# A change to a kernel

A Trainium2 kernel in raw Bass. Each change is traced through the code before it is run; then its result is given, and at the end why.

## The inputs

From the reference program:

~~~python
kernel_name = 'mk_lm_tower_d1_tok_ids512_r4_6e5a39'
~~~

The reference program's inputs, by name, type and shape:

~~~text
x: int32 [2, 1024]
mask_BS_i1_0: int32 [2, 1024]
itok_BS_0_999: int32 [2, 1024]
itok_BS_0_63: int32 [2, 1024]
mask_BS_i0_1: int32 [2, 1024]
mask_BS_b0_1: bool [2, 1024]
L0_tok_emb: float32 [128, 192]
L0_tok_Wq: float32 [2, 192, 192]
L0_tok_bq: float32 [2, 192]
L0_tok_Wk: float32 [2, 192, 192]
L0_tok_bk: float32 [2, 192]
L0_tok_Wv: float32 [2, 192, 192]
L0_tok_bv: float32 [2, 192]
L0_tok_Wo: float32 [2, 192, 192]
L0_tok_bo: float32 [2, 192]
L0_tok_W1: float32 [2, 768, 192]
L0_tok_b1: float32 [2, 768]
L0_tok_W2: float32 [2, 192, 768]
L0_tok_b2: float32 [2, 192]
L0_tok_g1: float32 [2, 192]
L0_tok_beta1: float32 [2, 192]
L0_tok_g2: float32 [2, 192]
L0_tok_beta2: float32 [2, 192]
L0_tok_gf: float32 [192]
L0_tok_betaf: float32 [192]
L0_tok_Wc: float32 [128, 192]
L0_tok_bc: float32 [128]
L0_attn_decay_logit: float32 [128]
L0_attn_W_out: float32 [128, 128]
L0_attn_b_out: float32 [128]
L0_attn_conv_w: float32 [128, 1, 5]
L0_attn_conv_b: float32 [128]
L0_attn_ln1_g: float32 [128]
L0_attn_ln1_b: float32 [128]
L0_attn_ln2_g: float32 [128]
L0_attn_ln2_b: float32 [128]
L0_attn_W1: float32 [256, 128]
L0_attn_b1: float32 [256]
L0_attn_W2: float32 [128, 256]
L0_attn_b2: float32 [128]
L0_ffn_Wg: float32 [128, 8]
L0_ffn_bg: float32 [8]
L0_ffn_W1: float32 [8, 128, 512]
L0_ffn_b1: float32 [8, 512]
L0_ffn_W2: float32 [8, 512, 128]
L0_ffn_b2: float32 [8, 128]
~~~

## The kernel

This version passes the check below. Parts that the changes do not touch are left out, as marked.

~~~python
from contextlib import ExitStack
import numpy as np
import concourse.bass as bass
from concourse import mybir
ALU = mybir.AluOpType
ACT = mybir.ActivationFunctionType
AX = mybir.AxisListType
F32 = mybir.dt.float32
BF16 = mybir.dt.bfloat16
F16 = mybir.dt.float16
I32 = mybir.dt.int32
U8 = mybir.dt.uint8
P = 128
B, T = 2, 1024
NB = T // P
CH = 512
NC = T // CH
BPC = CH // P
L, D, H, FF = 2, 192, 12, 768
DH = D // H
DLO, DHI = D // 2, D // 2
DM = 128
HID = 256
KC = 5
E, EH = 8, 512
EPS = 1e-5
BAND_OUT = -1e9
KB_HI, KB_LO = -9984.0, -16.0
HI, MID = 0, DH
Q_HI, Q_MID, Q_LO = 2 * DH, 4 * DH, 5 * DH
K_HI, K_MID, K_LO = 4 * DH, 2 * DH, 3 * DH
HG = 8
PARTS = 4
TURNS = (0, 2, 3)
NPIECE = 96
R_BIAS = 96
R_FULL = 98
R_MAX = 100
K_NAT = 100
K_ALL = 103
VW = 3 * DH + 1
HH = H // 2
LEAD = 24
PV_LAG = 4
NT = (B * T + E * (P - 1)) // P
REGION = B * T + P
ROWS = E * REGION
RW = 2 * DM + 2
NO_TOKEN = float(1 << 30)
XBUF, WBUF, OBUF = 8, 3, 4
WB = EH + EH // P + DM
NN = B * NB
BPQ = 4
QT = NN // BPQ
DEPTH = 13
RT_BASE = 0
RT_STARTS = RT_BASE + E
RT_TILE = RT_STARTS + B * NB
RT_E = RT_TILE + NT
RT_TOKEN = RT_E + E
RT_PREFER = RT_TOKEN + NN
RT_WIDTH = RT_PREFER + E
SHARE = 6
RING = 6
GW = HH * VW
T0 = 320
U = NB * H
ORDER = (1, 2, 3, 0, 4, 5, 6, 7)
ROW = U - LEAD
def block_of(i):
    return ORDER[i] if i < NB else i - NB
def window(n):
    return [m for m in (n - 1, n, n + 1) if 0 <= m < NB]
def program(nc, x, xcol, pad, emb, wqkv, wo, w1, w2, lnr, lnl, lnf, wc, ident, band, cols, decay, convw, wout, bo2, owner,
            ln12, aw1, ab1, aw2, ab2, wg, bg, mwb, mw2, mb2, route, earlier, qrows, krows, out):
    with ExitStack() as ctx:
        def sb(name, shape, dt):
            return ctx.enter_context(nc.sbuf_tensor(name, shape, dt))
        def sem(name):
            return ctx.enter_context(nc.semaphore(name))
        ps = [ctx.enter_context(nc.psum_tensor(f"bank{i}", [P, CH], F32)) for i in range(8)]
# ... lines 82 to 156 left out
        before = sb("before", [P, P], BF16)
# ... lines 158 to 166 left out
        with ExitStack() as layers:
            def lsb(name, shape, dt):
                return layers.enter_context(nc.sbuf_tensor(name, shape, dt))
            stack = lsb("stack", [P, 2 * H, T], BF16)
            p32 = lsb("p32", [P, RING, 3 * P], F32)
            p1 = lsb("p1", [P, RING, 3 * P], F16)
            p2 = lsb("p2", [P, RING, 3 * P], F16)
# ... lines 174 to 201 left out
        xs = nc.dram_tensor("xs", [ROWS, RW], F32, kind="Internal").ap()
# ... lines 203 to 233 left out
        dve_own = sem("dve_own")
# ... lines 235 to 263 left out
        sg_mm = sem("sg_mm")
# ... lines 265 to 275 left out
        t_mm = sem("t_mm")
        exp_done = sem("exp_done")
        p1_cast = sem("p1_cast")
        p2_pool = sem("p2_pool")
        p2_dve = sem("p2_dve")
        pv_mm = sem("pv_mm")
        comb = sem("comb")
        at_mm = sem("at_mm")
        at_copied = sem("at_copied")
# ... lines 285 to 340 left out
        per_layer = [
            (1, (f_mm, f_max, f_norm, ft_mm, f1_ready, f2_ready, og_mm, og_ready, oc_mm, oc_copied, v0_mm, v0_ready, glob_ready,
                 wq_ready)),
            (2, (f_exp,)),
            (NB, (qk_mm, v_mm, qk_hi, qk_rest, qk_mid, qk_lo, qk_again, v_hi, v_rest, v_mid, v_lo, sg_mm, mt_mm, m_hi, m_rest,
                  m_mid, m_lo, eg_rest, et_mm, et_copied, dg_ready, eg_ready, at_mm, at_copied, ev_dve)),
            (2 * NB, (ev_act, comb, y_mm, y_stats, y_rstd, resid_ready, z_ready)),
            (3 * NB, (tr_mm,)),
            (U, (nat_mm, max_done, t_mm, exp_done, pv_mm)),
            (U - U // SHARE, (p2_pool,)),
            (U // SHARE, (p1_cast, p2_dve)),
            (2 * (FF // P), (h_mm, h_relu)),
            (48 * NB // 2, m_in),
        ]
        START = {s.num: [n * q for q in range(B * L + 1)] for n, group in per_layer for s in group}
        for s in (z_mm, ln_out):
            START[s.num] = [NB * (q // L) * (2 * L - 1) + 2 * NB * (q % L) for q in range(B * L + 1)]
        class Link:
            def __init__(self, eng, own):
                self.eng, self.own, self.count = eng, own, 0
            def link(self, ins):
                self.count += 1
                ins.then_inc(self.own, 1)
                self.eng.wait_ge(self.own, self.count)
            def mark(self, ins):
                self.count += 1
                ins.then_inc(self.own, 1)
                return self.count
        def blk(n, k=1):
            return slice(n * P, (n + k) * P)
        def nat_bank(v):
            return ps[6 + v % 2] if v < LEAD else ps[v % 2]
        def early_step(j, part):
            return -LEAD + PARTS * (j - 3) + part if j >= 3 else None
        def half(b):
            return slice(b * HH, (b + 1) * HH)
# ... lines 377 to 385 left out
        def _(sp):
            rnd = 0
            def at(s, k, q=None):
                return START[s.num][rnd if q is None else q] + k
            def load_qkv(l):
                w = wqkv[bass.ds(l, 1), :, :].rearrange("o k n -> (o k) n")
                sp.dma_start(wqa[:, :], w[0:DLO, :]).then_inc(wqkv_in, 16)
                sp.dma_start(wqb[0:DHI + 1, :], w[DLO:D + 1, :]).then_inc(wqkv_in, 16)
            def load_rest(l):
                o = wo[bass.ds(l, 1), :, :].rearrange("o k n -> (o k) n")
                a = w1[bass.ds(l, 1), :, :].rearrange("o k n -> (o k) n")
                b = w2[bass.ds(l, 1), :, :].rearrange("o k n -> (o k) n")
                r = lnr[bass.ds(l, 1), :, :].to_broadcast([P, 5, D])
                g = lnl[bass.ds(l, 1), :, :].rearrange("o k n -> (o k) n")
                for dst, src in ((woa[:, :], o[0:DLO, :]), (wob[0:DHI + 1, :], o[DLO:D + 1, :]),
                                 (w1a[:, :], a[0:DLO, :]), (w1b[0:DHI + 1, :], a[DLO:D + 1, :]),
                                 (w2s[:, :, :], b.rearrange("(j p) n -> p j n", p=P)),
                                 (lnrow[:, :, :], r),
                                 (lna[:, :], g[0:DLO, :]), (lnb[0:DHI, :], g[DLO:D, :])):
                    sp.dma_start(dst, src).then_inc(wrest_in, 16)
            def load_ids(b):
                sp.dma_start(idsi, x[b:b + 1, :].to_broadcast([P, T])).then_inc(ids_in, 16)
            def load_rows(b):
                sp.dma_start(padu[:, :], pad[b:b + 1, :]).then_inc(pad_in, 16)
                sp.dma_start(idt[:, :], xcol[bass.ds(b, 1), :, :].rearrange("o p n -> (o p) n")).then_inc(idt_in, 16)
# ... lines 411 to 417 left out
            for b in range(B):
                for l in range(L):
# ... lines 420 to 435 left out
                            sp.dma_start(stack[R_MAX + i:R_MAX + i + 1, 0:H, blk(n)],
                                         mtr[:, n % 2, i, :]).then_inc(m_in[n % 2], 16)
                    if rnd + 1 < B * L:
                        sp.wait_ge(v_mm, at(v_mm, NB))
                        load_qkv(1 - l)
                    if l == L - 1 and b + 1 < B:
                        sp.wait_ge(p2_pool, at(p2_pool, U - U // SHARE))
                        sp.wait_ge(p2_dve, at(p2_dve, U // SHARE))
                        load_ids(b + 1)
                        sp.wait_ge(kb_ready, b + 1)
                        sp.wait_ge(gathered, 16 * NB * (b + 1))
                        load_rows(b + 1)
            sp.wait_ge(y_mm, START[y_mm.num][B * L])
# ... lines 449 to 461 left out
        def _(pool):
            rnd = 0
            def at(s, k, q=None):
                return START[s.num][rnd if q is None else q] + k
# ... lines 466 to 472 left out
            for t in (zrow[:, :], selb[:, :, :, :], xn[:, :, :]):
                ch.link(nc.gpsimd.memset(t, 0.0))
            pool.drain().then_inc(late_ready, 1)
            def rstd_of(j):
                pool.wait_ge(y_stats, at(y_stats, j + 1))
                nc.gpsimd.tensor_tensor(rstd[:, j % 4:j % 4 + 1], ve[:, j % 4:j % 4 + 1], colc[:, 3:4],
                                        ALU.pow).then_inc(y_rstd, 1)
            def residual(b, j):
                k, n = j // NB, b * NB + block_of(j)
                pool.wait_ge(z_ready, at(z_ready, j + 1))
                ch.link(nc.gpsimd.tensor_tensor(resid[:, n, :], zt[:, j % 4, :], lnrow[:, 2 * k, :], ALU.mult))
                nc.gpsimd.tensor_tensor(resid[:, n, :], resid[:, n, :], lnrow[:, 2 * k + 1, :],
                                        ALU.add).then_inc(resid_ready, 1)
            for b in range(B):
                for l in range(L):
                    rnd = b * L + l
                    def step(s):
                        u = s - 1
                        n, o = divmod(s + H, H)
                        if 0 <= n < NB and o == 5:
                            pool.wait_ge(eg_ready, at(eg_ready, n + 1))
                            nc.gpsimd.tensor_tensor(egh[:, n % 4, 1, :], eg[:, n % 4, :], egh[:, n % 4, 0, :],
                                                    ALU.subtract).then_inc(eg_rest, 1)
                        if 0 <= u < U and u % SHARE != SHARE - 1:
                            pool.wait_ge(exp_done, at(exp_done, u + 1))
                            if u >= RING:
                                pool.wait_ge(pv_mm, at(pv_mm, u - RING + 1))
                            w = len(window(u // H)) * P
                            nc.gpsimd.tensor_tensor(p2[:, u % RING, 0:w], p32[:, u % RING, 0:w], p1[:, u % RING, 0:w],
                                                    ALU.subtract).then_inc(p2_pool, 1)
                        if 0 <= u < U and u % SHARE == SHARE - 1:
                            pool.wait_ge(exp_done, at(exp_done, u + 1))
                            if u >= RING:
                                pool.wait_ge(pv_mm, at(pv_mm, u - RING + 1))
                            w = len(window(u // H)) * P
                            nc.gpsimd.tensor_copy(p1[:, u % RING, 0:w], p32[:, u % RING, 0:w]).then_inc(p1_cast, 1)
                    for j in range(NB + 1):
                        if j < NB:
                            q, k = nat[:, j % 2, 0:H, :], nat[:, j % 2, H:2 * H, :]
                            def again(t, at, src):
                                return nc.gpsimd.tensor_copy(
                                    t[:, :, at:at + 2 * DH].rearrange("p h (i d) -> p h i d", d=DH),
                                    t[:, :, src:src + DH].unsqueeze(2).to_broadcast([P, H, 2, DH]))
                            pool.wait_ge(qk_hi, at(qk_hi, j + 1))
                            again(q, Q_HI, HI)
                            again(k, K_HI, HI)
                            pool.wait_ge(qk_mid, at(qk_mid, j + 1))
                            nc.gpsimd.tensor_copy(q[:, :, Q_MID:Q_MID + DH], q[:, :, MID:MID + DH])
                            nc.gpsimd.tensor_copy(k[:, :, K_MID:K_MID + DH], k[:, :, MID:MID + DH]).then_inc(qk_again, 1)
                            if l == 0:
                                pool.wait_ge(idt_in, 16 * (b + 1))
                                nc.gpsimd.indirect_dma_start(
                                    out=resid[:, b * NB + j, :], out_offset=None, in_=emb[:, :],
                                    in_offset=bass.IndirectOffsetOnAxis(ap=idt[:, j:j + 1], axis=0)).then_inc(gathered, 16)
                        for part in range(PARTS):
                            if early_step(j, part) is not None:
                                step(early_step(j, part))
                    for s in range(0, U + 18):
                        step(s)
                    pool.wait_ge(wrest_in, 128 * (rnd + 1))
                    ch.link(nc.gpsimd.tensor_tensor(lnrow[:, 1, :], lnrow[:, 1, :], lnrow[:, 4, :], ALU.add))
                    for kind, j in seq_c(rnd):
                        if kind == "y":
                            rstd_of(j)
                        if kind == "z":
                            residual(b, j)
            pool.wait_ge(const_in, 16 * len(consts))
            nc.gpsimd.tensor_tensor(bo2b[:, 0, :], bo2b[:, 0, :], bo2b[:, 1, :], ALU.add).then_inc(bo2_ready, 1)
            pool.wait_ge(bo2_ready, 1)
            for t in range(NN + DEPTH + BPQ + 1):
                i = t - 5
                if 0 <= i < NN:
                    pool.wait_ge(x1_ready, i + 1)
                    nc.gpsimd.tensor_tensor(h0[:, i, :], h0[:, i, :], ab2b[:, :], ALU.add)
                    nc.gpsimd.tensor_tensor(x1[:, i, :], x1[:, i, :], bo2b[:, 0, :], ALU.add).then_inc(xb_ready, 1)
# ... lines 548 to 578 left out
        def _(act):
            rnd = 0
            def at(s, k, q=None):
                return START[s.num][rnd if q is None else q] + k
            for dst, src in ((idf[:, :], ident), (bandf[:, :, :], band), (own[:, :, :], owner)):
                act.dma_start(dst, src).then_inc(ident_in, 16)
            def emb_out(b, k):
                c, i = divmod(k, 2)
                act.wait_ge(emb_mm, 2 * NC * b + k + 1)
                nc.scalar.activation((xa[:, c * CH:(c + 1) * CH], xb[0:DHI, c * CH:(c + 1) * CH])[i], ps[6 + i][0:DLO, :],
                                     ACT.Copy).then_inc(emb_cp, 1)
            def first_pieces(j, q):
                act.wait_ge(qk_mm, at(qk_mm, j + 1, q))
                if j >= 2:
                    act.wait_ge(tr_mm, at(tr_mm, 3 * (j - 1), q))
                nc.scalar.activation(nat[:, j % 2, :, HI:HI + DH],
                                     ps[j % 2][:, 0:2 * D].rearrange("p (h d) -> p h d", d=DH),
                                     ACT.Copy).then_inc(qk_hi, 1)
# ... lines 597 to 603 left out
            def norm_out(j, k, dst, gb):
                act.wait_ge(z_mm, at(z_mm, j + 1))
                bank = ps[4 + j % 2]
                for i, (d, (g, o)) in enumerate(zip(dst, gb)):
                    ins = nc.scalar.activation(d, bank[0:d.shape[0], i * P:(i + 1) * P], ACT.Identity, bias=o, scale=g)
                ins.then_inc(ln_out, 1)
            for b in range(B):
                for l in range(L):
                    rnd = b * L + l
                    def step(s):
                        if s == ROW + 13:
                            act.wait_ge(f_max, at(f_max, 1))
                            nc.scalar.activation(pfull[:, 0, 0:CH], ps[0][0:H, :], ACT.Exp, bias=fst[:, 0:1],
                                                 accum_out=fst[:, 1:2]).then_inc(f_exp, 1)
                            nc.scalar.activation(pfull[:, 0, CH:T], ps[1][0:H, :], ACT.Exp, bias=fst[:, 0:1],
                                                 accum_out=fst[:, 2:3]).then_inc(f_exp, 1)
                        if s == ROW + 16:
                            act.wait_ge(ft_mm, at(ft_mm, 1))
                            nc.scalar.activation(f12[:, :, 0, :], ps[0][:, 0:NB * H].rearrange("p (n h) -> p n h", h=H),
                                                 ACT.Copy).then_inc(f1_ready, 1)
                        if s == U + 5:
                            act.wait_ge(oc_mm, at(oc_mm, 1))
                            nc.scalar.activation(ata[:, 0:1], ps[2][0:DLO, 0:1], ACT.Copy)
                            nc.scalar.activation(atb[0:DHI, 0:1], ps[2][0:DHI, 8:9], ACT.Copy).then_inc(oc_copied, 1)
                        n, o = divmod(s + H, H)
                        if 0 <= n < NB and o == 2:
                            act.wait_ge(dg_ready, at(dg_ready, n + 1))
                            nc.scalar.activation(eg[:, n % 4, :], dg0[:, n % 4, :], ACT.Exp)
                            nc.scalar.activation(egh[:, n % 4, 0, :], dg0[:, n % 4, :], ACT.Exp).then_inc(eg_ready, 1)
                            act.wait_ge(mt_mm, at(mt_mm, n + 1))
                            if n >= 2:
                                act.wait_ge(m_in[n % 2], at(m_in[n % 2], 48 * (n // 2)))
                            nc.scalar.activation(mtr[:, n % 2, 0, :], m_ps, ACT.Copy).then_inc(m_hi, 1)
                        if 0 <= n < NB and o == 4:
                            act.wait_ge(m_rest, at(m_rest, n + 1))
                            nc.scalar.activation(mtr[:, n % 2, 1, :], r_ps, ACT.Copy).then_inc(m_mid, 1)
                        if 0 <= n < NB and o == 9:
                            act.wait_ge(et_mm, at(et_mm, n + 1))
                            nc.scalar.activation(egt[:, n % 2, :], eg_ps, ACT.Copy).then_inc(et_copied, 1)
                        if 0 <= s < U:
                            w = len(window(s // H)) * P
                            act.wait_ge(t_mm, at(t_mm, s + 1))
                            if s >= RING:
                                act.wait_ge(pv_mm, at(pv_mm, s - RING + 1))
                            ins = nc.scalar.activation(p32[:, s % RING, 0:w], ps[2 + s % 3][:, 0:w], ACT.Exp)
                            if s % SHARE != SHARE - 1:
                                ins = nc.scalar.activation(p1[:, s % RING, 0:w], ps[2 + s % 3][:, 0:w], ACT.Exp)
                            ins.then_inc(exp_done, 1)
                        for n in range(NB):
                            if s == H * n + 21:
                                act.wait_ge(at_mm, at(at_mm, n + 1))
                                t0 = n == 0
                                nc.scalar.activation(ata[:, n * P + t0:(n + 1) * P], ps[5][0:DLO, P + t0:2 * P], ACT.Copy)
                                nc.scalar.activation(atb[0:DHI, n * P + t0:(n + 1) * P],
                                                     ps[5][0:DHI, 2 * P + t0:3 * P], ACT.Copy).then_inc(at_copied, 1)
                    def evacuate(b, g):
                        act.wait_ge(tr_mm, at(tr_mm, 3 * b + g + 1))
                        nc.scalar.activation(
                            stack[0:NPIECE, g * HG:(g + 1) * HG, blk(b)],
                            psb[3 + (3 * b + g) % 2][0:NPIECE, :].rearrange("p (h t) -> p h t", t=P),
                            ACT.Copy).then_inc(ev_act, 1)
                    for j in range(NB + 1):
# ... lines 666 to 681 left out
                                                     ps[2][:, 0:D].rearrange("p (h d) -> p h d", d=DH),
                                                     ACT.Copy).then_inc(v_mid, 1)
                            if part == 3 and j >= 1:
                                evacuate(j - 1, 2)
                            if early_step(j, part) is not None:
                                step(early_step(j, part))
                    for s in range(0, U + 18):
                        step(s)
                    act.wait_ge(wrest_in, 128 * (rnd + 1))
                    for kind, i in seq_c(rnd):
                        if kind == "emb":
                            emb_out(b + 1, i)
                        if kind == "next":
# ... lines 695 to 769 left out
        def _(dve):
            rnd = 0
            def at(s, k, q=None):
                return START[s.num][rnd if q is None else q] + k
            ch = Link(dve, dve_own)
            def constants():
                dve.wait_ge(const_in, 16 * len(consts))
                for k in range(KC):
                    nc.vector.tensor_scalar(diag[:, k, :], idf[:, :], cw[:, k:k + 1], None, ALU.mult)
                nc.vector.tensor_copy(seenb[:, :], base_of)
                dve.wait_ge(decay_ready, 1)
                ch.link(nc.vector.tensor_scalar(dcol[:, 2:3], dcol[:, 1:2], 1.0, None, ALU.add))
                ch.link(nc.vector.reciprocal(dcol[:, 3:4], dcol[:, 2:3]))
                ch.link(nc.vector.tensor_scalar(dcol[:, 2:3], dcol[:, 3:4], -1.0, 1.0, ALU.mult, ALU.add))
                ch.link(nc.vector.tensor_scalar(wos[:, :], wos[:, :], dcol[:, 2:3], None, ALU.mult))
            def scale_queries(q):
                dve.wait_ge(wqkv_in, 32 * (q + 1))
                nc.vector.tensor_scalar(wqa[:, 0:D], wqa[:, 0:D], 0.25, None, ALU.mult)
                nc.vector.tensor_scalar(wqb[0:DHI + 1, 0:D], wqb[0:DHI + 1, 0:D], 0.25, None,
                                        ALU.mult).then_inc(wq_ready, 1)
            def one_hot(b):
                dve.wait_ge(ids_in, 16 * (b + 1))
                nc.vector.tensor_scalar(oneh, idsi, colc[:, 0:1], None, ALU.is_equal).then_inc(onehot_ready, 1)
            def pad_rows(b):
                dve.wait_ge(pad_in, 16 * (b + 1))
                if b:
                    dve.wait_ge(kb_out, 16 * H * b)
                ch.link(nc.vector.tensor_copy(padw[0], padu[:, :].bitcast(U8)))
                ch.link(nc.vector.tensor_copy(padw[1], padw[0]))
                ch.link(nc.vector.memset(padw[0][:, 0:1], 1.0))
                for i in range(4):
                    ins = nc.vector.tensor_scalar(kbrow[:, i, :], padw[i // 2], (KB_HI, KB_LO)[i % 2], None, ALU.mult)
                ins.then_inc(kb_ready, 1)
# ... lines 803 to 806 left out
            def stats(j, src):
                ch.link(nc.vector.bn_stats(stt_[:, j % 4, :], src))
                ch.link(nc.vector.bn_aggr(mv[:, j % 4, :], stt_[:, j % 4, :]))
                nc.vector.tensor_scalar(ve[:, j % 4:j % 4 + 1], mv[:, j % 4, 1:2], EPS, None, ALU.add).then_inc(y_stats, 1)
            def normed(j, src, dst):
                dve.wait_ge(y_rstd, at(y_rstd, j + 1))
                return nc.vector.tensor_scalar(dst, src, mv[:, j % 4, 0:1], rstd[:, j % 4:j % 4 + 1],
                                               ALU.subtract, ALU.mult)
            def heads(t):
                return t.rearrange("p (h d) -> p h d", d=DH)
            for b in range(B):
                for l in range(L):
                    rnd = b * L + l
                    def global_key():
                        dve.wait_ge(setup, 2)
                        dve.wait_ge(kb_out, 16 * H * (b + 1))
                        dve.wait_ge(rows_in, 32)
                        dve.wait_ge(ev_act, at(ev_act, 2))
                        dve.wait_ge(ev_dve, at(ev_dve, 1))
                        nc.vector.tensor_scalar(k0s[0:K_NAT, :], stack[0:K_NAT, H:2 * H, 0], colc[0:K_NAT, 1:2], None, ALU.mult)
                        nc.vector.tensor_scalar(q0s[0:K_NAT, :, :].rearrange("p a b -> p (a b)")[:, 0:H * H:H + 1],
                                                stack[0:K_NAT, 0:H, 0], colc[0:K_NAT, 1:2], colc[0:K_NAT, 2:3],
                                                ALU.mult, ALU.add).then_inc(glob_ready, 1)
                    def global_value():
                        dve.wait_ge(v0_mm, at(v0_mm, 1))
                        dve.wait_ge(ident_in, 48)
                        for g in range(2):
                            ins = nc.vector.tensor_tensor(v0d[:, g, :], ps[6 + g][0:2 * H, 0:GW], own[:, g, :], ALU.mult)
                        ins.then_inc(v0_ready, 1)
                    def step(s):
                        v = s + LEAD
                        if s == ROW + 12:
                            dve.wait_ge(f_mm, at(f_mm, 1))
                            nc.vector.tensor_reduce(fst[:, 2:3], ps[0][0:H, :], AX.X, ALU.max, negate=True)
                            ch.link(nc.vector.tensor_reduce(fst[:, 3:4], ps[1][0:H, :], AX.X, ALU.max, negate=True))
                            nc.vector.tensor_tensor(fst[:, 0:1], fst[:, 2:3], fst[:, 3:4], ALU.min).then_inc(f_max, 1)
                        if s == ROW + 14:
# ... lines 844 to 848 left out
                        if s == ROW + 17:
                            dve.wait_ge(f1_ready, at(f1_ready, 1))
                            nc.vector.tensor_tensor(f12[:, :, 1, :], ps[0][:, 0:NB * H].rearrange("p (n h) -> p n h", h=H),
                                                    f12[:, :, 0, :], ALU.subtract).then_inc(f2_ready, 1)
                        if s == U - 1:
                            dve.wait_ge(og_mm, at(og_mm, 1))
                            def by_piece(t):
                                return t.rearrange("p (h w) -> p h w", w=VW)[:, :, 0:3 * DH].rearrange(
                                    "p h (i d) -> p i h d", d=DH)
                            for g in range(2):
                                ins = nc.vector.tensor_tensor(
                                    og[:, :, g * HH * DH:(g + 1) * HH * DH].rearrange("p i (h d) -> p i h d", d=DH),
                                    by_piece(ps[1 - g][0:2 * H, 0:GW]), by_piece(own[:, g, :]), ALU.mult)
                            ins.then_inc(og_ready, 1)
                        n, o = divmod(s + H, H)
                        cn, cr = divmod(s - 10, H)
                        g, cr = divmod(cr, HH)
                        combine = 0 <= cn < NB and cr == 0
                        pv = ps[6 + g][:, 0:GW].rearrange("p (h w) -> p h w", w=VW)
                        pieces_sum = ps[6 + g][:, T0:T0 + HH * DH].rearrange("p (h d) -> p h d", d=DH)
                        if combine:
                            dve.wait_ge(pv_mm, at(pv_mm, H * cn + HH * (g + 1)))
                            nc.vector.tensor_reduce(pieces_sum, pv[:, :, 0:3 * DH].rearrange("p h (i d) -> p h d i", d=DH),
                                                    AX.X, ALU.add)
                            c_link = ch.mark(nc.vector.reciprocal(den[:, g, :], pv[:, :, 3 * DH]))
                        if v < U:
                            vn, h = divmod(v, H)
                            w = len(window(vn)) * P
                            dve.wait_ge(nat_mm, at(nat_mm, v + 1))
                            nc.vector.tensor_reduce(nmx[:, vn % 3, h:h + 1], nat_bank(v)[:, 0:w], AX.X, ALU.max,
                                                    negate=True).then_inc(max_done, 1)
                        u = s - 2
                        if 0 <= u < U and u % SHARE == SHARE - 1:
                            dve.wait_ge(p1_cast, at(p1_cast, u // SHARE + 1))
                            if u >= RING:
                                dve.wait_ge(pv_mm, at(pv_mm, u - RING + 1))
                            w = len(window(u // H)) * P
                            nc.vector.tensor_tensor(p2[:, u % RING, 0:w], p32[:, u % RING, 0:w], p1[:, u % RING, 0:w],
                                                    ALU.subtract).then_inc(p2_dve, 1)
                        if 0 <= n < NB and o == 0:
                            if n >= 1:
# ... lines 890 to 895 left out
                        if 0 <= n < NB and o == 4:
                            dve.wait_ge(m_hi, at(m_hi, n + 1))
                            nc.vector.tensor_tensor(r_ps, m_ps, mtr[:, n % 2, 0, :], ALU.subtract).then_inc(m_rest, 1)
                        if 0 <= n < NB and o == 6:
                            dve.wait_ge(m_mid, at(m_mid, n + 1))
# ... lines 901 to 909 left out
                    for j in range(NB + 1):
# ... lines 911 to 919 left out
                        for part in range(PARTS):
# ... lines 921 to 923 left out
                            if part == 2 and j < NB:
                                dve.wait_ge(qk_mid, at(qk_mid, j + 1))
                                nc.vector.tensor_tensor(q[:, :, Q_LO:Q_LO + DH], r[:, 0:H, :], q[:, :, MID:MID + DH], ALU.subtract)
                                nc.vector.tensor_tensor(k[:, :, K_LO:K_LO + DH], r[:, H:2 * H, :], k[:, :, MID:MID + DH],
                                                        ALU.subtract).then_inc(qk_lo, 1)
                                dve.wait_ge(v_mid, at(v_mid, j + 1))
                                nc.vector.tensor_tensor(vst[:, j, :, 2 * DH:3 * DH], rv, vst[:, j, :, DH:2 * DH],
                                                        ALU.subtract).then_inc(v_lo, 1)
                            if part == 2 and j >= 1:
                                dve.wait_ge(tr_mm, at(tr_mm, 3 * (j - 1) + 2))
                                nc.vector.tensor_copy(
                                    stack[0:NPIECE, HG:2 * HG, blk(j - 1)],
                                    psb[3 + (3 * (j - 1) + 1) % 2][0:NPIECE, :].rearrange("p (h t) -> p h t", t=P)).then_inc(ev_dve, 1)
                            if early_step(j, part) is not None:
                                step(early_step(j, part))
                    for s in range(0, U + 18):
                        step(s)
                    dve.wait_ge(gathered, 16 * NB * (b + 1))
                    for kind, i in seq_c(rnd):
                        if kind == "hid" and i == 0 and rnd + 1 < B * L:
                            scale_queries(rnd + 1)
                            if l == L - 1:
# ... lines 946 to 967 left out
            def each(t):
                return t.unsqueeze(1).to_broadcast([P, BPQ, E])
# ... lines 970 to 985 left out
            def place(q):
                hb = slice(q * BPQ, (q + 1) * BPQ)
                dve.wait_ge(lg_exp, q + 1)
                ch.link(nc.vector.tensor_reduce(gs[:, 2, hb], gt[:, 2, hb, :], AX.X, ALU.add))
                nc.vector.reciprocal(trow[:, hb, 2 * DM], gs[:, 2, hb])
                dve.wait_ge(rank_mm, q + 1)
                ch.link(nc.vector.tensor_tensor(
                    rnk[:, 0, :, :], ps[2][:, 0:BPQ * E].rearrange("p (n e) -> p n e", e=E), each(seenb[:, :]), ALU.add))
                ch.link(nc.vector.tensor_tensor(rnk[:, 1, :, :], rnk[:, 0, :, :], selb[:, q, 0:BPQ, :], ALU.mult))
                ch.link(nc.vector.tensor_reduce(slotf[:, hb], rnk[:, 1, :, :], AX.X, ALU.add))
                ch.link(nc.vector.tensor_tensor(seenb[:, :], ps[2][:, BPQ * E:(BPQ + 1) * E], seenb[:, :], ALU.add))
                nc.vector.tensor_copy(slot[:, hb], slotf[:, hb]).then_inc(slot_ready, 1)
# ... lines 998 to 1047 left out
                def normal(dst, src, kind, r):
                    return nc.vector.tensor_scalar(dst, src, mean[:, p, kind, 0:1], rs[:, p, r:r + 1], ALU.subtract, ALU.mult)
# ... lines 1050 to 1086 left out
            def each_tile(t):
                return t.unsqueeze(2).to_broadcast([P, NT, E])
            def each_e(t):
                return t.unsqueeze(1).to_broadcast([P, NT, E])
# ... lines 1091 to 1113 left out
            def expert(i):
                return dve.value_load(toi[0:1, 0, i:i + 1], min_val=0, max_val=E - 1)
# ... lines 1116 to 1137 left out
        def _(pe):
            rnd = 0
            def at(s, k, q=None):
                return START[s.num][rnd if q is None else q] + k
            mm = nc.tensor.matmul
            def ln_transpose(j, zc, width):
                pe.wait_ge(z_ready, at(z_ready, zc + 1))
                if zc >= 2:
                    pe.wait_ge(ln_out, at(ln_out, zc - 1))
                bank = ps[4 + zc % 2]
                if width == D:
                    nc.tensor.transpose(bank[0:DLO, 0:P], zt[:, zc % 4, 0:DLO], idf[:, :])
                    ins = nc.tensor.transpose(bank[0:DHI, P:2 * P], zt[:, zc % 4, DLO:D], idf[:, :])
                else:
                    ins = nc.tensor.transpose(bank[:, 0:P], zt[:, zc % 4, 0:P], idf[:, :])
                ins.then_inc(z_mm, 1)
            def embed(b, k):
                c, i = divmod(k, 2)
                if k == 0:
                    pe.wait_ge(onehot_ready, b + 1)
                if k >= 2:
                    pe.wait_ge(emb_cp, 2 * NC * b + k - 1)
                elif b:
                    pe.wait_ge(h_relu, at(h_relu, 2 * (FF // P) - 1 + k))
                mm(ps[6 + i][0:DLO, :], embs[:, i * DLO:(i + 1) * DLO], oneh[:, c * CH:(c + 1) * CH], start=True,
                   stop=True).then_inc(emb_mm, 1)
            def input_of(j, q):
                if q % L:
                    pe.wait_ge(ln_out, at(ln_out, NB + j + 1, q - 1))
                else:
                    pe.wait_ge(emb_cp, 2 * NC * (q // L) + 2 * (j // BPC) + 2)
# ... lines 1169 to 1184 left out
            def project_v(j, q):
                if j == 0 and q:
                    pe.wait_ge(z_ready, at(z_ready, 2 * NB - 1, q - 1))
                if j >= 1:
                    pe.wait_ge(v_lo, at(v_lo, j, q))
                mm(ps[2][:, 0:D], xa[:, blk(j)], wqa[:, 2 * D:3 * D], start=True, stop=False)
                mm(ps[2][:, 0:D], xb[0:DHI + 1, blk(j)], wqb[0:DHI + 1, 2 * D:3 * D], start=False,
                   stop=True).then_inc(v_mm, 1)
# ... lines 1193 to 1212 left out
            for b in range(B):
                for l in range(L):
# ... lines 1215 to 1234 left out
                    def step(s):
# ... lines 1236 to 1295 left out
                        n, o = divmod(s + H + 1, H)
                        if 0 <= n < NB and o == 0:
                            if n == 0:
                                pe.wait_ge(glob_ready, at(glob_ready, 1))
                            if n >= 1:
                                pe.wait_ge(et_copied, at(et_copied, n))
                            if n >= 3:
                                pe.wait_ge(at_copied, at(at_copied, n - 2))
                            for g in range(H):
                                ins = mm(ps[5][:, g:g + 1], stack[0:K_NAT, g, blk(n)], k0s[0:K_NAT, g:g + 1],
                                         start=True, stop=True)
                            ins.then_inc(sg_mm, 1)
                        if 0 <= n < NB and o == 3:
                            pe.wait_ge(dg_ready, at(dg_ready, n + 1))
                            nc.tensor.transpose(m_ps, nm[:, :], idf[:, :]).then_inc(mt_mm, 1)
                        if 0 <= n < NB and o == 9:
                            pe.wait_ge(m_lo, at(m_lo, n + 1))
                            pe.wait_ge(eg_rest, at(eg_rest, n + 1))
                            nc.tensor.transpose(eg_ps, egh[:, n % 4, :, :].rearrange("p i h -> p (i h)"),
                                                idh[:, :]).then_inc(et_mm, 1)
                        n, o = divmod(s - 20, H)
                        if 0 <= n < NB and o == 0:
                            if n >= NB - 2:
                                pe.wait_ge(at_copied, at(at_copied, n))
                                pe.wait_ge(et_copied, at(et_copied, NB))
                            pe.wait_ge(comb, at(comb, 2 * n + 2))
                            nc.tensor.transpose(ps[5][0:DLO, P:2 * P], att[:, n % 2, 0:DLO], idf[:, :])
                            nc.tensor.transpose(ps[5][0:DHI, 2 * P:3 * P], att[:, n % 2, DLO:D],
                                                idf[:, :]).then_inc(at_mm, 1)
                        if 0 <= s < U:
# ... lines 1326 to 1328 left out
                            if s == 0:
                                pe.wait_ge(max_done, at(max_done, LEAD))
                                pe.wait_ge(v_lo, at(v_lo, NB))
                                pe.wait_ge(ev_act, at(ev_act, 2 * NB))
                                pe.wait_ge(ev_dve, at(ev_dve, NB))
                            if s >= 3:
                                pe.wait_ge(exp_done, at(exp_done, s - 2))
                            win = window(n)
                            for i, m in enumerate(win):
                                ins = mm(ps[2 + s % 3][:, blk(i)], stack[0:K_ALL, H + h, blk(m)],
                                         stack[0:K_ALL, h, blk(n)], start=True, stop=m == n)
                                if m != n:
                                    ins = mm(ps[2 + s % 3][:, blk(i)], idb[:, :], bandb[:, 1 if m < n else 0, :],
                                             start=False, stop=True)
                            ins.then_inc(t_mm, 1)
                        w = s - PV_LAG
                        if 0 <= w < U:
                            n, h = divmod(w, H)
                            g, i = divmod(h, HH)
                            if i == 0 and n >= 1:
                                pe.wait_ge(comb, at(comb, 2 * (n - 1) + g + 1))
                            if w % SHARE == SHARE - 1:
                                pe.wait_ge(p2_dve, at(p2_dve, w // SHARE + 1))
                            else:
                                pe.wait_ge(p2_pool, at(p2_pool, w + 1 - w // SHARE))
                            if i == 0:
                                pe.wait_ge(et_copied, at(et_copied, n + 1))
                                mm(ps[6 + g][:, 0:GW], egt[:, n % 2, :], v0d[:, g, :], start=True, stop=False)
                            win = window(n)
                            out_ps = ps[6 + g][:, i * VW:(i + 1) * VW]
                            for a, m in enumerate(win):
                                for pt in (p1, p2):
                                    ins = mm(out_ps, pt[:, w % RING, blk(a)], vst[:, m, h, :],
                                             start=False,
                                             stop=i == HH - 1 and a == len(win) - 1 and pt is p2)
                            ins.then_inc(pv_mm, 1)
                    for j in range(NB + 1):
                        if j < NB and (j or not rnd):
# ... lines 1367 to 1374 left out
                            if j >= 1 and part in TURNS:
                                turn(j - 1, TURNS.index(part))
                            if early_step(j, part) is not None:
                                step(early_step(j, part))
                            if part == 0 and j < NB and (j or not rnd):
                                project_v(j, rnd)
                    for s in range(0, U + 18):
                        step(s)
                    for kind, i in seq_c(rnd):
                        if kind == "emb":
                            embed(b + 1, i)
                        if kind == "next":
                            project(0, rnd + 1)
# ... lines 1388 to 1393 left out
                        if kind == "tr":
                            if i == 1:
                                pe.wait_ge(at_copied, at(at_copied, NB))
                            ln_transpose(i, i, D)
                        if kind == "hid":
# ... lines 1399 to 1406 left out
            def rank(q):
                pe.wait_ge(sel_ready, q + 1)
                if q:
                    pe.wait_ge(slot_ready, q)
                mm(ps[2][:, 0:(BPQ + 1) * E], before[:, :], selb[:, q, :, :].rearrange("p n e -> p (n e)"), start=True, stop=False)
                for m in range(BPQ):
                    ins = mm(ps[2][:, (m + 1) * E:(BPQ + 1) * E], onesb[:, :],
                             selb[:, q, m:m + 1, :].to_broadcast([P, BPQ - m, E]), start=False, stop=m == BPQ - 1)
                ins.then_inc(rank_mm, 1)
# ... lines 1416 to 1513 left out
    def y(i):
        seq.append(("y", i))
        if i >= 1:
            seq.append(("z", i - 1))
# ... lines 1518 to 1535 left out
def seq_c(rnd):
    last = rnd % L == L - 1
    seq = []
    for kind, i in _seq_c():
        if kind == "tr" and i >= NB and last:
            continue
        if rnd + 1 < B * L:
            if (kind, i) == ("tr", 14) and not last:
                seq.append(("next", 0))
            if (kind, i) == ("tr", 15) and not last:
                seq.append(("next_v", 0))
            if last and kind == "y" and i >= NB + BPC:
                seq.append(("emb", i - NB - BPC))
        seq.append((kind, i))
    if rnd + 1 < B * L and last:
        seq += [("next", 0), ("next_v", 0)]
    return seq
_OUTS = [((2, 1024, 128), 'float32')]
def kernel(**inputs):
# ... lines 1555 to 1562 left out
    def cat(ws, bs):
        w = _np.concatenate([_np.transpose(g[t + n], (0, 2, 1)) for n in ws], axis=2)
        r = _np.concatenate([g[t + n][:, None, :] for n in bs], axis=2)
        return _np.concatenate([w, r], axis=1)
    def row(v):
        return v.reshape(1, -1)
    def columns(*vs):
        return _np.stack(vs, axis=-1)
# ... lines 1571 to 1612 left out
    for name, v in arrays.items():
        v = _np.ascontiguousarray(v)
        held[f"in_{name}"] = v
        args.append(nc.dram_tensor(f"in_{name}", v.shape, _mybir.dt.from_np(v.dtype), kind="ExternalInput").ap())
    for i, (shape, dtype) in enumerate(_OUTS):
        args.append(nc.dram_tensor(f"out_{i}", shape, _mybir.dt.from_np(_np.dtype(dtype)), kind="ExternalOutput").ap())
# ... lines 1619 to 1622 left out
~~~

## The check

Each version is built for the chip and then run in the instruction-level simulator with its race detector on. The run must end, and the outputs must be finite and agree with the reference within bounds. A version can fail by a data race, a semaphore race, a deadlock, NaN or inf, wrong values, a read of memory that it has not written, or a refusal by the build. The simulator fills memory that was never written with NaN and refuses most reads of bytes that still belong to an earlier tile.

## Change 1, to the kernel above

~~~diff
--- before.py
+++ after.py
@@ -41,7 +41,7 @@
 VW = 3 * DH + 1
 HH = H // 2
 LEAD = 24
-PV_LAG = 4
+PV_LAG = 7
 NT = (B * T + E * (P - 1)) // P
 REGION = B * T + P
 ROWS = E * REGION
@@ -61,7 +61,7 @@
 RT_PREFER = RT_TOKEN + NN
 RT_WIDTH = RT_PREFER + E
 SHARE = 6
-RING = 6
+RING = 10
 GW = HH * VW
 T0 = 320
 U = NB * H
@@ -347,8 +347,9 @@
             (2 * NB, (ev_act, comb, y_mm, y_stats, y_rstd, resid_ready, z_ready)),
             (3 * NB, (tr_mm,)),
             (U, (nat_mm, max_done, t_mm, exp_done, pv_mm)),
-            (U - U // SHARE, (p2_pool,)),
-            (U // SHARE, (p1_cast, p2_dve)),
+            (U // 2 // SHARE, (p1_cast,)),
+            (U // 2 - U // 2 // SHARE, (p2_pool,)),
+            (U // SHARE, (p2_dve,)),
             (2 * (FF // P), (h_mm, h_relu)),
             (48 * NB // 2, m_in),
         ]
@@ -439,7 +440,7 @@
                         sp.wait_ge(v_mm, at(v_mm, NB))
                         load_qkv(1 - l)
                     if l == L - 1 and b + 1 < B:
-                        sp.wait_ge(p2_pool, at(p2_pool, U - U // SHARE))
+                        sp.wait_ge(p2_pool, at(p2_pool, U // 2 - U // 2 // SHARE))
                         sp.wait_ge(p2_dve, at(p2_dve, U // SHARE))
                         load_ids(b + 1)
                         sp.wait_ge(kb_ready, b + 1)
@@ -487,25 +488,23 @@
                 for l in range(L):
                     rnd = b * L + l
                     def step(s):
-                        u = s - 1
+                        p = s // 2 - 1
                         n, o = divmod(s + H, H)
                         if 0 <= n < NB and o == 5:
                             pool.wait_ge(eg_ready, at(eg_ready, n + 1))
                             nc.gpsimd.tensor_tensor(egh[:, n % 4, 1, :], eg[:, n % 4, :], egh[:, n % 4, 0, :],
                                                     ALU.subtract).then_inc(eg_rest, 1)
-                        if 0 <= u < U and u % SHARE != SHARE - 1:
-                            pool.wait_ge(exp_done, at(exp_done, u + 1))
+                        if s % 2 == 0 and 0 <= p < U // 2:
+                            u = 2 * p
+                            pool.wait_ge(exp_done, at(exp_done, u + 2))
                             if u >= RING:
-                                pool.wait_ge(pv_mm, at(pv_mm, u - RING + 1))
-                            w = len(window(u // H)) * P
-                            nc.gpsimd.tensor_tensor(p2[:, u % RING, 0:w], p32[:, u % RING, 0:w], p1[:, u % RING, 0:w],
-                                                    ALU.subtract).then_inc(p2_pool, 1)
-                        if 0 <= u < U and u % SHARE == SHARE - 1:
-                            pool.wait_ge(exp_done, at(exp_done, u + 1))
-                            if u >= RING:
-                                pool.wait_ge(pv_mm, at(pv_mm, u - RING + 1))
-                            w = len(window(u // H)) * P
-                            nc.gpsimd.tensor_copy(p1[:, u % RING, 0:w], p32[:, u % RING, 0:w]).then_inc(p1_cast, 1)
+                                pool.wait_ge(pv_mm, at(pv_mm, u - RING + 2))
+                            two, w = slice(u % RING, u % RING + 2), len(window(u // H)) * P
+                            if p % SHARE == SHARE - 1:
+                                nc.gpsimd.tensor_copy(p1[:, two, 0:w], p32[:, two, 0:w]).then_inc(p1_cast, 1)
+                            else:
+                                nc.gpsimd.tensor_tensor(p2[:, two, 0:w], p32[:, two, 0:w], p1[:, two, 0:w],
+                                                        ALU.subtract).then_inc(p2_pool, 1)
                     for j in range(NB + 1):
                         if j < NB:
                             q, k = nat[:, j % 2, 0:H, :], nat[:, j % 2, H:2 * H, :]
@@ -527,7 +526,7 @@
                         for part in range(PARTS):
                             if early_step(j, part) is not None:
                                 step(early_step(j, part))
-                    for s in range(0, U + 18):
+                    for s in range(0, U + PV_LAG + 14):
                         step(s)
                     pool.wait_ge(wrest_in, 128 * (rnd + 1))
                     ch.link(nc.gpsimd.tensor_tensor(lnrow[:, 1, :], lnrow[:, 1, :], lnrow[:, 4, :], ALU.add))
@@ -646,11 +645,11 @@
                             if s >= RING:
                                 act.wait_ge(pv_mm, at(pv_mm, s - RING + 1))
                             ins = nc.scalar.activation(p32[:, s % RING, 0:w], ps[2 + s % 3][:, 0:w], ACT.Exp)
-                            if s % SHARE != SHARE - 1:
+                            if s // 2 % SHARE != SHARE - 1:
                                 ins = nc.scalar.activation(p1[:, s % RING, 0:w], ps[2 + s % 3][:, 0:w], ACT.Exp)
                             ins.then_inc(exp_done, 1)
                         for n in range(NB):
-                            if s == H * n + 21:
+                            if s == H * n + PV_LAG + 17:
                                 act.wait_ge(at_mm, at(at_mm, n + 1))
                                 t0 = n == 0
                                 nc.scalar.activation(ata[:, n * P + t0:(n + 1) * P], ps[5][0:DLO, P + t0:2 * P], ACT.Copy)
@@ -685,7 +684,7 @@
                                 evacuate(j - 1, 2)
                             if early_step(j, part) is not None:
                                 step(early_step(j, part))
-                    for s in range(0, U + 18):
+                    for s in range(0, U + PV_LAG + 14):
                         step(s)
                     act.wait_ge(wrest_in, 128 * (rnd + 1))
                     for kind, i in seq_c(rnd):
@@ -834,7 +833,7 @@
                             ins = nc.vector.tensor_tensor(v0d[:, g, :], ps[6 + g][0:2 * H, 0:GW], own[:, g, :], ALU.mult)
                         ins.then_inc(v0_ready, 1)
                     def step(s):
-                        v = s + LEAD
+                        v, u = s + LEAD, s - 5
                         if s == ROW + 12:
                             dve.wait_ge(f_mm, at(f_mm, 1))
                             nc.vector.tensor_reduce(fst[:, 2:3], ps[0][0:H, :], AX.X, ALU.max, negate=True)
@@ -861,7 +860,7 @@
                                     by_piece(ps[1 - g][0:2 * H, 0:GW]), by_piece(own[:, g, :]), ALU.mult)
                             ins.then_inc(og_ready, 1)
                         n, o = divmod(s + H, H)
-                        cn, cr = divmod(s - 10, H)
+                        cn, cr = divmod(s - PV_LAG - HH, H)
                         g, cr = divmod(cr, HH)
                         combine = 0 <= cn < NB and cr == 0
                         pv = ps[6 + g][:, 0:GW].rearrange("p (h w) -> p h w", w=VW)
@@ -877,9 +876,8 @@
                             dve.wait_ge(nat_mm, at(nat_mm, v + 1))
                             nc.vector.tensor_reduce(nmx[:, vn % 3, h:h + 1], nat_bank(v)[:, 0:w], AX.X, ALU.max,
                                                     negate=True).then_inc(max_done, 1)
-                        u = s - 2
-                        if 0 <= u < U and u % SHARE == SHARE - 1:
-                            dve.wait_ge(p1_cast, at(p1_cast, u // SHARE + 1))
+                        if 0 <= u < U and u // 2 % SHARE == SHARE - 1:
+                            dve.wait_ge(p1_cast, at(p1_cast, u // 2 // SHARE + 1))
                             if u >= RING:
                                 dve.wait_ge(pv_mm, at(pv_mm, u - RING + 1))
                             w = len(window(u // H)) * P
@@ -936,7 +934,7 @@
                                     psb[3 + (3 * (j - 1) + 1) % 2][0:NPIECE, :].rearrange("p (h t) -> p h t", t=P)).then_inc(ev_dve, 1)
                             if early_step(j, part) is not None:
                                 step(early_step(j, part))
-                    for s in range(0, U + 18):
+                    for s in range(0, U + PV_LAG + 14):
                         step(s)
                     dve.wait_ge(gathered, 16 * NB * (b + 1))
                     for kind, i in seq_c(rnd):
@@ -1299,21 +1297,21 @@
                                 pe.wait_ge(glob_ready, at(glob_ready, 1))
                             if n >= 1:
                                 pe.wait_ge(et_copied, at(et_copied, n))
-                            if n >= 3:
-                                pe.wait_ge(at_copied, at(at_copied, n - 2))
                             for g in range(H):
                                 ins = mm(ps[5][:, g:g + 1], stack[0:K_NAT, g, blk(n)], k0s[0:K_NAT, g:g + 1],
                                          start=True, stop=True)
                             ins.then_inc(sg_mm, 1)
                         if 0 <= n < NB and o == 3:
                             pe.wait_ge(dg_ready, at(dg_ready, n + 1))
+                            if n >= 3:
+                                pe.wait_ge(at_copied, at(at_copied, n - 2))
                             nc.tensor.transpose(m_ps, nm[:, :], idf[:, :]).then_inc(mt_mm, 1)
                         if 0 <= n < NB and o == 9:
                             pe.wait_ge(m_lo, at(m_lo, n + 1))
                             pe.wait_ge(eg_rest, at(eg_rest, n + 1))
                             nc.tensor.transpose(eg_ps, egh[:, n % 4, :, :].rearrange("p i h -> p (i h)"),
                                                 idh[:, :]).then_inc(et_mm, 1)
-                        n, o = divmod(s - 20, H)
+                        n, o = divmod(s - PV_LAG - 16, H)
                         if 0 <= n < NB and o == 0:
                             if n >= NB - 2:
                                 pe.wait_ge(at_copied, at(at_copied, n))
@@ -1347,10 +1345,11 @@
                             g, i = divmod(h, HH)
                             if i == 0 and n >= 1:
                                 pe.wait_ge(comb, at(comb, 2 * (n - 1) + g + 1))
-                            if w % SHARE == SHARE - 1:
-                                pe.wait_ge(p2_dve, at(p2_dve, w // SHARE + 1))
+                            p = w // 2
+                            if p % SHARE == SHARE - 1:
+                                pe.wait_ge(p2_dve, at(p2_dve, 2 * (p // SHARE) + w % 2 + 1))
                             else:
-                                pe.wait_ge(p2_pool, at(p2_pool, w + 1 - w // SHARE))
+                                pe.wait_ge(p2_pool, at(p2_pool, p + 1 - p // SHARE))
                             if i == 0:
                                 pe.wait_ge(et_copied, at(et_copied, n + 1))
                                 mm(ps[6 + g][:, 0:GW], egt[:, n % 2, :], v0d[:, g, :], start=True, stop=False)
@@ -1378,7 +1377,7 @@
                                 step(early_step(j, part))
                             if part == 0 and j < NB and (j or not rnd):
                                 project_v(j, rnd)
-                    for s in range(0, U + 18):
+                    for s in range(0, U + PV_LAG + 14):
                         step(s)
                     for kind, i in seq_c(rnd):
                         if kind == "emb":
~~~

### Trace

1. The hunks, in order.
 - Constants: `PV_LAG` 4→7, `RING` 6→10. This touches p32, p1, p2.
 - `per_layer`: new totals for p1_cast and p2_pool.
 - SP: the p2_pool total waited for before `load_ids`.
 - Pool: pairs `u, u+1` per instruction, plus a new loop end.
 - ACT: the p1 exp is skipped by pair; the at copy goes to `H * n + PV_LAG + 17`; new loop end.
 - DVE: `u = s - 5`, combine at `s - PV_LAG - HH`, cast test by pair; new loop end.
 - PE: the at_copied wait moves from the sg block to the mt block (bank ps[5]); the at transposes go to `s - PV_LAG - 16`; new p2 waits; new loop end.

2. Constants and space. p32 goes from 6·384·4 = 9216 to 15360 bytes per partition, and p1 and p2 from 4608 to 7680 each, so growth is 12288 bytes. The other tensors are largely left out, so no total can be formed. idsi and oneh are defined in unseen lines. The waits before `load_ids` show that its target relates to the p buffers, and larger buffers leave an alias at least as much room.

3. Counts. U = 96, giving 48 pairs. Cast pairs have p%6 = 5: p = 5, 11, …, 47, which is 8. So p1_cast = 48//6 = 8 and p2_pool = 48−8 = 40. DVE does u = 10, 11, 22, 23, …, 94, 95, which is 16 = U//SHARE. The START values match the increments, and SP waits for 40 and 16, all of the round's readers.

4. Pair slots. u is even and RING is 10, so `slice(u % RING, u % RING + 2)` takes 0:2 through 8:10 and never wraps. H = 12 is even, so u and u+1 share a block and one w. The operands are three-dimensional SBUF views with the dtypes used before; no PSUM operand reaches Pool.

5. PE waits on p2.
 - w = 0: p = 0, waits p2_pool 1.
 - w = 10: p = 5, waits p2_dve 0+0+1 = 1; w = 11 waits for 2.
 - w = 12: p = 6, waits p2_pool 6+1−1 = 6, the sixth Pool subtract (pairs 0–4, 6).
 - w = 95: p = 47, waits p2_dve 2·7+1+1 = 16.
 
 Each count names its own producer.

6. Does a ring slot get overwritten early? ACT at s = 10 waits for pv_mm 1, so slot 0's old P·V is finished. That P·V waited for the p2 whose producer read p32, so that reader is done too. Pool at u = 10 waits pv_mm 2, freeing slots 0 and 1; its cast writes p1 under the same count. DVE at u = 11 waits pv_mm 2, enough for slot 1. At u = 94, Pool waits for 86, meaning w = 84 and 85 are done. For a cast pair ACT omits p1 for both members, and PE's p2_dve wait follows p1_cast, so p1 is written before it is read. Across rounds, the new round's first t_mm follows all old pv matmuls in PE order; the Trainium skill's TensorE page says matmuls complete in program order. No early overwrite remains.

7. Can the engines wait in a circle?
 - Pool at even s handles u = s−2 and needs exps through s−1, issued by ACT at step s−1. It also needs pv of s−11, which PE does at step s−4.
 - DVE handles u at step u+5; the cast ran at Pool step at most u+2. PE needs it at step u+7.
 - Combine for (n, g) is at 12n+6g+13. Its last P·V, w = 12n+6g+5, is at PE step 12n+6g+12, and needs p2_dve for u up to that w; DVE finished u = 12n+6g+7 in the previous step.
 - PE's next use of the bank, at 12(n+1)+6g+7, waits for comb from step 12n+6g+13, which is earlier.
 
 No cycle appears here.

8. Ends of the loops. The end is 96+21 = 117, so the last step is 116. The last at transposes (n = 7) are at step 84+23 = 107, the ACT copy at 108, and the last combine at 84+19 = 103. Pool ends at s = 96 and DVE's last u at step 100. All fall inside. The early steps run −24 to −1, where p is negative and Pool does no pair.

9. The moved wait. sg(n) is at step 12n−13, and at(n−3) is now at 12(n−3)+23 = 12n−13 too, later in the same step. Keeping the wait in sg(n) would have blocked on a copy of transposes not yet issued. mt(n), at 12n−10, now waits at_copied n−2; ACT copies block n−3 at 12n−12. For n = 3: sg(3) and at(0) at 23, copy at 24, mt(3) at 26. That is consistent.

10. Are consecutive at transposes safe? at(5), at step 83, writes columns 128:384 of ps[5]; at(4) must be copied. mt(7) at step 74 waited at_copied 5, which covers blocks 0–4. at(6) and at(7) keep their own waits. Before at(5), eg(7) at step 80 waited m_lo 8, so the m_ps/r_ps work of n = 7 is over even if those views share the columns (they are defined in unseen lines).

11. Does at(n−3) now meet the reader of sg(n)? sg writes columns 0:12 of ps[5]; DVE's o = 0 block (partly left out) presumably reads them at 12n−12. at(n−3) writes columns 128:384 meanwhile, waiting only for comb 2(n−3)+2, already met. The bytes are disjoint, but bank and quadrants are shared and, for n = 7, nothing printed orders the two. The Trainium skill's PSUM page says TensorE writing while VectorE reads one bank × quadrant raises a collision, even at disjoint columns. This is a genuine hazard on silicon; whether this check reports it depends on whether its detector judges by bank or by bytes.

12. Evidence on that point. In the version that passes, at(n) was at 12n+20, the same step as eg(n+2) and after it, with no et_copied wait for n < 6. ACT then copied eg_ps behind an et_mm wait that does not itself cover those transposes. `pe.wait_ge(et_copied, at(et_copied, n))` before sg suggests eg_ps also lies in ps[5], though its definition is unseen. If so, the detector may already accept disjoint-column overlap in that bank. This leans toward acceptance without proving it.

13. Other rings. egt[n%2] is last read at PE step 12n+13. ACT rewrites it for n+2 after et_mm from PE step 12n+20, which follows in PE order. eg[n%4] for n+4 is rewritten near 12n+38, after dg_ready from DVE's own later program point. att's readers and writers both move by three, and at(n) waits comb 2n+2 from DVE step 12n+19.

14. Weighing. Counts, slots, order and loop ends all agree under the pair scheme. The riskiest new access is the at transposes in ps[5] beside DVE's sg read. The column overlap with mt is closed by the moved at_copied wait; the bank overlap stays open and would be a B if the check flags it. Unformed SBUF space is a smaller risk. The forecast is a pass, with B as the main alternative.

Verdict before the run: it passes the check (chance of passing: 69 in 100).

### Result

The version failed with a data race.

~~~text
PsumBankConflict: PSUM bank conflict (core 0): Activation READ(bank5) and the earlier DVE READ(bank5) both use PSUM bank 5, partitions 0-31, and nothing orders them: the earlier instruction is DVE instruction #132 and engine Activation is only synchronized with DVE instructions through #129.
Prior Instruction I-5647 : DVE TensorScalarPtr wait:S[sg_mm]>=4 out=[dt.float32@nm_set:[[12, 128], [1, 12]]] in=[dt.float32@bank5_set:[[512, 128], [1, 12]], -1, dt.float32@nmx_set:[[36, 128], [1, 12]]] op0=AluOpType.mult reverse0=False op1=AluOpType.min reverse1=False apply_transpose=False is_tensor_scalar_addr=False is_scalar_tensor_tensor=True is_tensor_tensor_scan=False negate_second_output=False  update:S[dve_own]++1
Current Instruction I-2595 : ACT Activation wait:S[at_mm]>=1 out=[dt.float32@ata_set+1:[[1024, 96], [1, 127]]] in=[dt.float32@bank5_set+129:[[512, 96], [1, 127]], 0, 1, 0] func=ActivationFunctionType.Copy 
~~~

## Trying a fix

Step 11 has the fault. `sg_mm>=4` marks DVE's sg(3) read, #132; `at_mm>=1` marks ACT's `ata` copy of block 0, synchronized only through #129. Moving `at_copied` behind sg exposed the transposes and ACT's copy. This repair drains block n-3 before sg(n), so both move three steps earlier.

~~~diff
--- before.py
+++ after.py
@@ -650,5 +650,5 @@
                             ins.then_inc(exp_done, 1)
                         for n in range(NB):
-                            if s == H * n + PV_LAG + 17:
+                            if s == H * n + PV_LAG + 14:
                                 act.wait_ge(at_mm, at(at_mm, n + 1))
                                 t0 = n == 0
@@ -1298,4 +1298,6 @@
                             if n >= 1:
                                 pe.wait_ge(et_copied, at(et_copied, n))
+                            if n >= 3:
+                                pe.wait_ge(at_copied, at(at_copied, n - 2))
                             for g in range(H):
                                 ins = mm(ps[5][:, g:g + 1], stack[0:K_NAT, g, blk(n)], k0s[0:K_NAT, g:g + 1],
@@ -1304,6 +1306,4 @@
                         if 0 <= n < NB and o == 3:
                             pe.wait_ge(dg_ready, at(dg_ready, n + 1))
-                            if n >= 3:
-                                pe.wait_ge(at_copied, at(at_copied, n - 2))
                             nc.tensor.transpose(m_ps, nm[:, :], idf[:, :]).then_inc(mt_mm, 1)
                         if 0 <= n < NB and o == 9:
@@ -1312,5 +1312,5 @@
                             nc.tensor.transpose(eg_ps, egh[:, n % 4, :, :].rearrange("p i h -> p (i h)"),
                                                 idh[:, :]).then_inc(et_mm, 1)
-                        n, o = divmod(s - PV_LAG - 16, H)
+                        n, o = divmod(s - PV_LAG - 13, H)
                         if 0 <= n < NB and o == 0:
                             if n >= NB - 2:
~~~

Transposes of block n now sit at step 12n+20 and their copy at 12n+21; sg(n+3), at 12n+23, waits for that copy, so DVE's read follows both. The second combine is at 12n+19, one step before the transposes that wait for it, which is enough unless a left-out DVE wait needs a later PE step. Semaphore totals and loop ends stay. A second fault hidden in the paired ring is the remaining risk, and it seems small. Chance of passing: 84 in 100.

The patched version passed the check.

The run confirms that draining block n-3 before sg(n) satisfies the check; the patched version was not run on a chip. The patch cures the fault with real semaphore order. "Step 11 has the fault" is too wide: that step named the PE write beside DVE's read, not ACT's read. The patch gives up the later place of the transposes, one step after the combine's 12n+19 instead of four. No hunk was tested alone.

## Why change 1 failed

The deciding rule comes from the message and the Trainium skill's PSUM page alike: two engines may not use one bank in the same quadrant unordered, even when both only read disjoint columns. Before the change, the wait in front of sg protected these lines. On trn2 the page reports `PSUM_COLLISION` for such a pair of reads, mostly with wrong data, so a chip run whose accesses overlap would be harmed (not run).

The trace in hindsight. Step 11 came close. It cited the right rule for bank 5, but it named the PE write and not ACT's copy `ps[5][0:DLO, P + t0:2 * P]`. That PE–DVE pair was unordered too, but only at n = 7 (no run shows it reported).

Step 12 then discounted the hazard, without ruling it out, by guessing that `eg_ps` lies in ps[5] and that the detector would therefore accept disjoint columns. The printed lines do not fix that bank, and the message refutes the conclusion for two readers. Step 9 closed with "That is consistent" after checking PE and ACT step numbers only. It never asked what the removed wait had ordered for DVE.

Step 9's remark that keeping the wait before sg would block at the new position holds. The patched version does not have the PE–DVE pair: sg(n) follows the copy of n − 3, and the transposes of n − 3 follow mt(n − 1), which waits `dg_ready` n and so likely covers the preceding sg read, that of n − 1.

To carry over. When a wait is moved past one PSUM producer to a later one, list every engine that touches the bank between the two places, readers against readers included, and check each pair by bank and quadrant even when the columns are disjoint.
